# A change to a kernel

A Trainium2 kernel in raw Bass. Each change is traced through the code before it is run; then its result is given, and at the end why.

## The inputs

From the reference program:

~~~python
kernel_name = 'mk_audio_tower_d1_tok_audfeat1024_r4_1b0c00'
~~~

The reference program's inputs, by name, type and shape:

~~~text
x: float32 [16, 375, 256]
L0_tok_W: float32 [256, 768]
L0_tok_b: float32 [256]
L0_attn_Wi: float32 [768, 256]
L0_attn_conv_w: float32 [384, 1, 4]
L0_attn_conv_b: float32 [384]
L0_attn_Wg: float32 [768, 384]
L0_attn_bg: float32 [768]
L0_attn_forget_base: float32 [384]
L0_attn_Wo: float32 [256, 384]
L0_ffn_w1: float32 [1024, 256]
L0_ffn_b1: float32 [1024]
L0_ffn_w2: float32 [256, 1024]
L0_ffn_b2: float32 [256]
~~~

## The kernel

This version passes the check below. Parts that the changes do not touch are left out, as marked.

~~~python
from contextlib import ExitStack
import concourse.bass as bass
from concourse import mybir
ALU = mybir.AluOpType
ACT = mybir.ActivationFunctionType
F32 = mybir.dt.float32
F32R = mybir.dt.float32r
P = 128
NSEQ = 16
T_IN = 375
DIM = 256
SHIFTS = (0, 3, 6)
T = T_IN - SHIFTS[-1]
TP = T + 1
TT = 123
NT = T // TT
KX = DIM // P
HID = 384
KH = HID // P
FF = 1024
KF = FF // P
# ... lines 22 to 24 left out
NJ = len(SHIFTS) * KX
LN_EPS = 1e-5
BETA_EPS = 1e-6
GATE_C = -8.0
S_CONVW, S_CONVB, S_BG, S_BASE, S_B1 = 0, 12, 15, 21, 24
S_COLS = 32
SP_STEPS = 20
BANK_FG = (7, 0, 1, 5, 6, 4)
BANK_T2 = (2, 3)
BANK_TOK = (7, 0, 1)
BANK_E = (5, 6, 4, 2, 3, 1, 5, 6)
# ... lines 36 to 41 stand in the diff
BANK_E_LAST = (6, 4, 1, 2, 3, 5, 6, 4)
BANK_FFN_LAST = {-2: (2, 3, 5), -1: (7, 0, 1)}
BANK_U = (7, 0, 1)
BANK_GATE = (2, 3, 4)
GATE_ORDER = (2, 0, 1)
BANK_ATT = (5, 6, 4)
BANK_FFN = 2
def need(eng, sem, value):
    if isinstance(value, int) and value <= 0:
        return
    eng.wait_ge(sem, value)
def parts(n):
    return LAST_PART if at(n, NSEQ - 1) else PART
def e_banks(n):
    return BANK_E_NEXT_LAST if at(n, NSEQ - 2) else BANK_E_LAST if at(n, NSEQ - 1) else BANK_E
def at(i, k):
    return isinstance(i, int) and i == k
def tower(nc, xT, wtokT, wiT, wgT, woT, w1T, w2T, params, rows, out):
    with ExitStack() as ctx:
        def sb(name, shape, dt=F32):
            return ctx.enter_context(nc.sbuf_tensor(name, shape, dt))
        def sem(name):
            return ctx.enter_context(nc.semaphore(name))
        ps = ctx.enter_context(nc.psum_tensor("ps", [P, 8, 512], F32))
        tok_wh, tok_wl = sb("tok_wh", [P, NJ, DIM], F32R), sb("tok_wl", [P, NJ, DIM], F32R)
        wi_h, wi_l = sb("wi_h", [P, KX, 2 * HID], F32R), sb("wi_l", [P, KX, 2 * HID], F32R)
        wg_h, wg_l = sb("wg_h", [P, KH, 2 * HID], F32R), sb("wg_l", [P, KH, 2 * HID], F32R)
        wo_h, wo_l = sb("wo_h", [P, KH, DIM], F32R), sb("wo_l", [P, KH, DIM], F32R)
        w1_sign = sb("w1_sign", [P, KX, FF], F32R)
        w2_sign = sb("w2_sign", [P, KF, DIM], F32R)
        stage_a, stage_b = sb("stage_a", [P, 2048]), sb("stage_b", [P, 2048])
        par = sb("par", [P, S_COLS])
        row = sb("row", [P, 2, DIM])
        alpha1 = sb("alpha1", [P, KF])
        alpha2 = sb("alpha2", [P, DIM])
# ... lines 77 to 80 left out
        ones = sb("ones", [P, P])
# ... lines 82 to 98 left out
        u_h, u_l = sb("u_h", [P, KH, TP], F32R), sb("u_l", [P, KH, TP], F32R)
        x1_h, x1_l = (u[:, :, :].rearrange("p a b -> p (a b)")[:, 0:KX * T_IN].rearrange("p (a b) -> p a b", a=KX)
                      for u in (u_h, u_l))
        gate = sb("gate", [P, 2, KH, T])
        decay = sb("decay", [P, KH, T])
        beta = sb("beta", [P, KH, T])
        state = sb("state", [P, KH, T])
        y_h, y_l = sb("y_h", [P, KH, T], F32R), sb("y_l", [P, KH, T], F32R)
        g = sb("g", [P, KF, T])
        stage_c = g[:, :, :].rearrange("p a b -> p (a b)")[:, 0:KH * 2 * HID]
        g_h, g_l = sb("g_h", [P, KF, T], F32R), sb("g_l", [P, KF, T], F32R)
        in_x = [sem("in_x0"), sem("in_x1")]
        in_tok = [sem("in_tok0"), sem("in_tok1")]
        in_wi, in_wg, in_wo = sem("in_wi"), sem("in_wg"), sem("in_wo")
        in_w1, in_w2, in_par, in_row = sem("in_w1"), sem("in_w2"), sem("in_par"), sem("in_row")
        out_stored = [sem("out_stored0"), sem("out_stored1")]
        consts_ready, ident_zero, ident_ready, pads_ready = (
# ... lines 116 to 122 stand in the diff
        tok_done, h_ready = sem("tok_done"), sem("h_ready")
        bn_ready = [sem("bn_ready1"), sem("bn_ready2")]
        sums_ready, terms_ready = [sem("sums1"), sem("sums2")], [sem("terms1"), sem("terms2")]
        veps_ready, rstd_ready = [sem("veps1"), sem("veps2")], [sem("rstd1"), sem("rstd2")]
        xn1_ready, t1_done, xa_hi, xa_lo = sem("xn1_ready"), sem("t1_done"), sem("xa_hi"), sem("xa_lo")
        gi_done = sem("gi_done")
        tap0_ready, taps, u_hi, u_lo = sem("tap0_ready"), sem("taps"), sem("u_hi"), sem("u_lo")
        gate_ready = sem("gate_ready")
        fg_done, tanh_ready = sem("fg_done"), sem("tanh_ready")
        decay_ready, sq_ready, ln_ready, beta_ready = (
            sem("decay_ready"), sem("sq_ready"), sem("ln_ready"), sem("beta_ready"))
        v_ready, xt_ready, scanned, y_ready, y_hi, y_lo = (
            sem("v_ready"), sem("xt_ready"), sem("scanned"), sem("y_ready"), sem("y_hi"), sem("y_lo"))
        att_done, h2_ready = sem("att_done"), sem("h2_ready")
        xn2_ready, t2_done, xb_hi, xb_lo = sem("xn2_ready"), sem("t2_done"), sem("xb_hi"), sem("xb_lo")
        ff1_done, g_ready, g_hi, g_lo = sem("ff1_done"), sem("g_ready"), sem("g_hi"), sem("g_lo")
        ffn_done, ffn_scaled, outb_ready, out_ready = (
            sem("ffn_done"), sem("ffn_scaled"), sem("outb_ready"), sem("out_ready"))
        def raw(a):
            return a.bitcast(F32)
# ... lines 143 to 158 left out
        def _(sp_eng):
            def load(n, p):
                need(sp_eng, x_split, n - 1)
                sp_eng.dma_start(x_raw[:, p], xT[n]).then_inc(in_x[p], 16)
            def store(n, p):
                need(sp_eng, out_ready, n + 1)
                sp_eng.dma_start(out[n], outb[0:TT, p]).then_inc(out_stored[p], 16)
            def store_tiles(n, p):
                for t in range(NT):
                    sp_eng.wait_ge(out_ready, n + 1 + t)
                    sp_eng.dma_start(out[n][:, t], outb[0:TT, p, t]).then_inc(out_stored[p], 16)
            load(0, 0)
            for k in (0, 1):
                cols = slice(k * NJ // 2 * DIM, (k + 1) * NJ // 2 * DIM)
                sp_eng.dma_start(stage_a[:, cols], wtokT[:, cols]).then_inc(in_tok[k], 16)
            sp_eng.dma_start(stage_b[:, 0:KX * 2 * HID], wiT).then_inc(in_wi, 16)
            load(1, 1)
            sp_eng.dma_start(stage_c[:, :], wgT).then_inc(in_wg, 16)
            sp_eng.wait_ge(w_hi, 2)
            sp_eng.wait_ge(w_lo, 2)
# ... lines 179 to 187 stand in the diff
                if exists(i - 1):
                    store(i - 1, 1 - p)
            steps(sp_eng, body)
            store_tiles(NSEQ - 1, (NSEQ - 1) % 2)
            sp_eng.wait_ge(out_stored[0], 16 * (NSEQ // 2))
            sp_eng.wait_ge(out_stored[1], 16 * (NSEQ // 2 - 1 + NT))
        @block.gpsimd
        def _(pool):
            pool.memset(ident[:, :], 0.0).then_inc(ident_zero, 1)
            pool.memset(ones[:, :], 1.0).then_inc(consts_ready, 1)
            pool.memset(mhalf[:, :], -0.5).then_inc(consts_ready, 1)
            pool.memset(ln_bias[:, :], 0.25 * (1.0 + BETA_EPS)).then_inc(consts_ready, 1)
            for padded in (xa_h, xa_l, xb_h, xb_l):
                pool.memset(raw(padded[:, :, T:TP]), 0.0).then_inc(pads_ready, 1)
# ... lines 202 to 204 left out
            pool.wait_ge(consts_ready, 3)
            def split_x(n, p):
                pool.wait_ge(x_hi, n + 1)
                hi, lo = (x1_h, x1_l) if at(n, 1) else (x_h[:, :, :], x_l[:, :, :])
                pool.tensor_tensor(lo, x_raw[:, p], raw(hi), ALU.subtract).then_inc(x_split, 1)
# ... lines 210 to 213 left out
            def residual(n, p):
                rsqrt(n, 1)
                if not at(n, 0) and not at(n, 1):
                    pool.wait_ge(out_stored[p], 8 * (n - p))
# ... lines 218 to 246 stand in the diff
            def finish(n, p):
                pool.wait_ge(outb_ready, n + 1)
                pool.wait_ge(ffn_scaled, n + 1)
                pool.tensor_tensor(outb[0:TT, p], outb[0:TT, p], ffn_s[0:TT], ALU.add).then_inc(out_ready, 1)
            def wg_low(k):
                pool.wait_ge(w_hi, 4)
                pool.tensor_tensor(wg_l[:, k], stage_c[:, k * 2 * HID:(k + 1) * 2 * HID], raw(wg_h[:, k]),
                                   ALU.subtract).then_inc(wg_lo, 1)
# ... lines 255 to 259 left out
            wg_low(2)
            pool.wait_ge(tok_done, 6)
# ... lines 262 to 267 stand in the diff
        def _(act):
            act.dma_start(par[:, :], params).then_inc(in_par, 16)
            act.dma_start(row[:, :, :], rows.partition_broadcast(P)).then_inc(in_row, 16)
            act.wait_ge(sp_step, 2)
            act.activation(sp[:, 2], sp[:, 1], ACT.Exp, scale=-1.0).then_inc(sp_exp, 1)
# ... lines 273 to 281 stand in the diff
                    need(act, tok_done, 3 * n)
                dst = x1_h if at(n, 1) else x_h[:, :, :]
                act.activation(dst, x_raw[:, p], ACT.Copy).then_inc(x_hi, 1)
# ... lines 285 to 289 left out
            hi_part(wi_h[:, :, :].rearrange("p a b -> p (a b)"), stage_b[:, 0:KX * 2 * HID], in_wi)
            hi_part(wg_h[:, :, :].rearrange("p a b -> p (a b)"), stage_c[:, :], in_wg)
            def xa_parts(n, banks):
                for c in range(KX):
                    act.wait_ge(t1_done, 2 * n + c + 1)
                    if c == 0:
                        need(act, gi_done, 6 * n)
                    act.activation(xa_h[:, c, 0:T], ps[:, banks[c], 0:T], ACT.Copy).then_inc(xa_hi, 1)
            def last_tap(n, chunks=range(KH)):
                for c in chunks:
                    act.wait_ge(gi_done, 6 * n + c + 1)
                    if c == 0:
                        need(act, v_ready, n)
                        need(act, u_lo, 3 * n)
# ... lines 304 to 317 stand in the diff
                for m in ms:
                    act.wait_ge(fg_done, 6 * n + m + 1)
                    if m == 0:
                        need(act, scanned, 3 * n)
                    if m == KH:
                        need(act, y_lo, n)
                    dst = decay[:, m] if m < KH else state[:, m - KH]
                    act.activation(dst, ps[:, BANK_FG[m], 0:T], ACT.Tanh, scale=0.5,
                                   bias=half_bg[:, m:m + 1]).then_inc(tanh_ready, 1)
            def xb_parts(n, banks=BANK_T2):
                for c in range(KX):
                    act.wait_ge(t2_done, 2 * n + c + 1)
                    if c == 0:
                        need(act, ff1_done, 8 * n)
                    act.activation(xb_h[:, c, 0:T], ps[:, banks[c], 0:T], ACT.Copy).then_inc(xb_hi, 1)
            def decays(n):
                act.preload_act_table_set("natural_log_exp_and_others")
                for c in range(KH):
                    if at(n, 0):
                        last_tap(1, [c])
                    act.wait_ge(tanh_ready, 6 * n + c + 1)
# ... lines 339 to 351 stand in the diff
                act.wait_ge(ln_ready, n + 1)
                act.activation(beta[:, :, :], beta[:, :, :], ACT.Exp, scale=0.5).then_inc(beta_ready, 1)
            def ffn_gelu(n, half, chunks=None):
                for c in chunks or range(*parts(n)[half]):
                    act.wait_ge(ff1_done, 8 * n + c + 1)
                    if c == parts(n)[half][0]:
                        need(act, g_lo, 2 * n if at(n, NSEQ - 1) else 2 * n - 1 + half)
                    act.activation(g[:, c], ps[:, e_banks(n)[c], 0:T], ACT.Gelu, scale=alpha1[:, c:c + 1],
                                   bias=par[:, S_B1 + c:S_B1 + c + 1]).then_inc(g_ready, 1)
            def ffn_hi(n, half):
                a, b = parts(n)[half]
                act.wait_ge(g_ready, 8 * n + b)
                need(act, ffn_done, n)
                act.activation(g_h[:, a:b], g[:, a:b],
# ... lines 366 to 371 left out
            def y_part(n):
                act.wait_ge(y_ready, n + 1)
                need(act, att_done, 3 * n)
                act.activation(y_h[:, :, :], state[:, :, :], ACT.Copy).then_inc(y_hi, 1)
# ... lines 376 to 394 stand in the diff
                decays(n)
                act.preload_act_table_set("gelu_and_others")
                gates_tanh(n, range(KH, 2 * KH))
                ffn_gelu(n - 1, 0, range(0, 3))
                y_part_chunk(n, 0)
                ffn_gelu(n - 1, 0, range(3, 4))
                y_part_chunk(n, 1)
                ffn_gelu(n - 1, 0, range(4, 6))
                y_part_chunk(n, 2)
                ffn_hi(n - 1, 0)
                ffn_gelu(n - 1, 1)
                ffn_hi(n - 1, 1)
            def body(i, p):
                if at(i, 0):
                    return first(i, p)
                if at(i, NSEQ - 1):
# ... lines 411 to 417 stand in the diff
                    act.wait_ge(alpha_ready, 1)
                else:
                    xb_parts(i - 1)
                    decays(i)
# ... lines 422 to 433 stand in the diff
            steps(act, body)
            n = NSEQ - 1
            xb_parts(n, BANK_T2_LAST)
            for part in range(len(parts(n))):
                ffn_gelu(n, part)
                ffn_hi(n, part)
        @block.vector
        def _(dve):
            step = [0]
            def sp_op(ins):
                step[0] += 1
                ins.then_inc(sp_step, 1)
# ... lines 446 to 451 left out
            def softplus():
# ... lines 453 to 458 left out
                for k in range(last, 0, -1):
                    src = sp[:, 4] if k < last else sp[:, 5]
                    if k == last:
                        ins = dve.memset(sp[:, 5], 0.0)
                        ins.then_inc(sp_step, 1)
                        step[0] += 1
                        dve.wait_ge(sp_step, step[0])
                    sp_op(dve.scalar_tensor_tensor(out=sp[:, 4], in0=src, scalar=1.0 / (2 * k + 1), in1=sp[:, 3],
                                                   op0=ALU.add, op1=ALU.mult))
                sp_op(dve.scalar_tensor_tensor(out=sp[:, 4], in0=sp[:, 4], scalar=1.0, in1=sp[:, 2],
                                               op0=ALU.add, op1=ALU.mult))
                sp_op(dve.tensor_scalar(sp[:, 0], base, 0.0, 0.5 * GATE_C, ALU.max, ALU.mult))
                sp_op(dve.scalar_tensor_tensor(out=decay_c[:, :], in0=sp[:, 4], scalar=GATE_C, in1=sp[:, 0],
                                               op0=ALU.mult, op1=ALU.add))
                assert step[0] == SP_STEPS
            def lo_part(k, dst, src, hi):
                dve.wait_ge(w_hi, k)
                dve.tensor_tensor(dst, src, raw(hi), ALU.subtract).then_inc(w_lo, 1)
            def flat(a):
                return a[:, :, :].rearrange("p a b -> p (a b)")
            for k in (0, 1):
# ... lines 480 to 491 stand in the diff
                    if t == 0:
                        need(dve, outb_ready, n - 1)
                    dve.tensor_tensor(h[0:TT, p, t], ps[0:TT, BANK_TOK[t], 0:DIM], row[0:TT, 0],
                                      ALU.add).then_inc(h_ready, 1)
                    dve.wait_ge(h_ready, 3 * n + t + 1)
                    dve.bn_stats(stats[0][0:TT, t], h[0:TT, p, t]).then_inc(bn_ready[0], 1)
            def moments(n, which):
                st, mo = stats[which][0:TT], moment[which]
                dve.wait_ge(bn_ready[which], 3 * n + 3)
                dve.tensor_tensor(mo[0:TT, :, 0:2], st[:, :, 1:3], st[:, :, 4:6], ALU.add).then_inc(sums_ready[which], 1)
                dve.tensor_tensor(mo[0:TT, :, 2], st[:, :, 1], st[:, :, 4], ALU.subtract).then_inc(sums_ready[which], 1)
                dve.wait_ge(sums_ready[which], 2 * n + 2)
                dve.tensor_scalar(mo[0:TT, :, 3], mo[0:TT, :, 1], 1.0 / DIM, LN_EPS, ALU.mult,
                                  ALU.add).then_inc(terms_ready[which], 1)
                dve.scalar_tensor_tensor(out=mo[0:TT, :, 4], in0=mo[0:TT, :, 2], scalar=0.25, in1=mo[0:TT, :, 2],
                                         op0=ALU.mult, op1=ALU.mult).then_inc(terms_ready[which], 1)
                dve.tensor_scalar(mean[which][0:TT, :], mo[0:TT, :, 0], 0.5, None, ALU.mult).then_inc(
                    terms_ready[which], 1)
                dve.wait_ge(terms_ready[which], 3 * n + 3)
                dve.tensor_tensor(var_eps[which][0:TT, :], mo[0:TT, :, 3], mo[0:TT, :, 4], ALU.add).then_inc(
                    veps_ready[which], 1)
            def norm(n, p, which, xn, ready, transposed):
                dve.wait_ge(rstd_ready[which], n + 1)
                need(dve, transposed, 2 * n)
                for t in range(NT):
                    dve.tensor_scalar(xn[0:TT, t], h[0:TT, p, t], mean[which][0:TT, t:t + 1],
                                      rstd[which][0:TT, t:t + 1], ALU.subtract, ALU.mult).then_inc(ready, 1)
            def xa_low(n, banks):
                for c in range(KX):
                    dve.wait_ge(xa_hi, 2 * n + c + 1)
                    dve.tensor_tensor(xa_l[:, c, 0:T], ps[:, banks[c], 0:T], raw(xa_h[:, c, 0:T]),
                                      ALU.subtract).then_inc(xa_lo, 1)
# ... lines 524 to 531 left out
            def tap(c, d):
                w = S_CONVW + TAPS * c + 3 - d
                dve.scalar_tensor_tensor(out=uc[:, c, d:T], in0=ps[:, BANK_U[c], 0:T - d],
                                         scalar=par[:, w:w + 1], in1=uc[:, c, d:T],
# ... lines 536 to 549 stand in the diff
                dve.wait_ge(tanh_ready, 6 * n + 6)
                dve.scalar_tensor_tensor(out=state[:, :, :], in0=state[:, :, :], scalar=1.0, in1=uc[:, :, :],
                                         op0=ALU.add, op1=ALU.mult).then_inc(v_ready, 1)
            def xb_low(n, banks=BANK_T2):
                for c in range(KX):
                    dve.wait_ge(xb_hi, 2 * n + c + 1)
                    dve.tensor_tensor(xb_l[:, c, 0:T], ps[:, banks[c], 0:T], raw(xb_h[:, c, 0:T]),
                                      ALU.subtract).then_inc(xb_lo, 1)
            def scale_input(n, a=0, b=KH):
# ... lines 559 to 561 left out
                ins = dve.tensor_tensor(state[:, a:b], state[:, a:b], beta[:, a:b], ALU.mult)
                if b == KH:
                    ins.then_inc(xt_ready, 1)
            def recur(n, chunks=range(KH)):
                dve.wait_ge(xt_ready, n + 1)
                for c in chunks:
                    dve.tensor_tensor_scan(state[:, c], decay[:, c], state[:, c], 0.0, ALU.mult,
                                           ALU.add).then_inc(scanned, 1)
            def gated(n, p):
                dve.wait_ge(scanned, 3 * n + 3)
                dve.wait_ge(gate_ready, 3 * n + 3)
                dve.tensor_tensor(state[:, :, :], state[:, :, :], gate[:, p], ALU.mult).then_inc(y_ready, 1)
            def y_low(n):
                dve.wait_ge(y_hi, n + 1)
                dve.tensor_tensor(y_l[:, :, :], state[:, :, :], raw(y_h[:, :, :]), ALU.subtract).then_inc(y_lo, 1)
            def ffn_low(n, half):
                a, b = parts(n)[half]
                dve.wait_ge(g_hi, 2 * n + half + 1)
                dve.tensor_tensor(g_l[:, a:b], g[:, a:b], raw(g_h[:, a:b]), ALU.subtract).then_inc(g_lo, 1)
            def add_att(n, p):
                banks = BANK_ATT_LAST if at(n, NSEQ - 1) else BANK_ATT
                for t in range(NT):
                    dve.wait_ge(att_done, 3 * n + t + 1)
                    dve.tensor_tensor(h[0:TT, p, t], h[0:TT, p, t], ps[0:TT, banks[t], 0:DIM],
                                      ALU.add).then_inc(h2_ready, 1)
                for t in range(NT):
                    dve.wait_ge(h2_ready, 3 * n + t + 1)
                    dve.bn_stats(stats[1][0:TT, t], h[0:TT, p, t]).then_inc(bn_ready[1], 1)
                moments(n, 1)
            def scale_ffn(n):
                dve.wait_ge(ffn_done, n + 1)
                need(dve, out_ready, n)
                for t in range(NT):
                    ins = dve.tensor_tensor(ffn_s[0:TT, t], ffn_tile(n, t), alpha2[0:TT, :], ALU.mult)
                ins.then_inc(ffn_scaled, 1)
# ... lines 597 to 599 left out
            norm(0, 0, 0, xn1, xn1_ready, t1_done)
            add_tok(1, 1)
# ... lines 602 to 622 stand in the diff
                    dve.wait_ge(decay_ready, 3 * n + c + 1)
                    ins = dve.tensor_tensor(beta[:, c], decay[:, c], decay[:, c], ALU.mult)
                ins.then_inc(sq_ready, 1)
                xb_low(n - 1)
                def input_chunk(c):
                    dve.wait_ge(tanh_ready, 6 * n + KH + c + 1)
                    dve.scalar_tensor_tensor(out=state[:, c], in0=state[:, c], scalar=1.0, in1=uc[:, c],
                                             op0=ALU.add, op1=ALU.mult).then_inc(v_ready, 1)
                def scale_chunk(c):
# ... lines 632 to 634 left out
                    dve.tensor_tensor(state[:, c], state[:, c], beta[:, c], ALU.mult).then_inc(xt_ready, 1)
                def scan_chunk(c):
                    dve.wait_ge(xt_ready, n + 1 + c)
                    dve.tensor_tensor_scan(state[:, c], decay[:, c], state[:, c], 0.0, ALU.mult,
                                           ALU.add).then_inc(scanned, 1)
                def gated_chunk(c):
                    dve.wait_ge(scanned, 3 * n + 1 + c)
                    if c == 0:
                        dve.wait_ge(gate_ready, 3 * n + 3)
                    dve.tensor_tensor(state[:, c], state[:, c], gate[:, p, c], ALU.mult).then_inc(y_ready, 1)
                def low_chunk(c):
                    dve.wait_ge(y_hi, n + 1 + c)
                    dve.tensor_tensor(y_l[:, c], state[:, c], raw(y_h[:, c]), ALU.subtract).then_inc(y_lo, 1)
# ... lines 648 to 667 left out
            def body(i, p):
# ... lines 669 to 673 left out
                if at(i, 1):
                    add_att(0, 0)
                    norm(0, 0, 1, xn2, xn2_ready, t2_done)
# ... lines 677 to 685 stand in the diff
                moments(i + 1, 0)
                scale_input(i, 0, 2)
                norm(i + 1, 1 - p, 0, xn1, xn1_ready, t1_done)
                scale_input(i, 2, 3)
                recur(i, range(0, 1))
# ... lines 691 to 705 stand in the diff
                scale_ffn(i - 1)
            steps(dve, body)
# ... lines 708 to 714 left out
            for t in range(NT):
                dve.wait_ge(ffn_done, n + 1 + t)
                dve.tensor_tensor(ffn_s[0:TT, t], ffn_tile(n, t), alpha2[0:TT, :],
                                  ALU.mult).then_inc(ffn_scaled, 1)
                dve.wait_ge(ffn_scaled, n + 1 + t)
                dve.tensor_tensor(outb[0:TT, p, t], outb[0:TT, p, t], ffn_s[0:TT, t], ALU.add).then_inc(out_ready, 1)
        @block.tensor
        def _(pe):
            def split_product(acc, pairs, first=True, last=True):
                for k, (a, b) in enumerate(pairs):
                    ins = pe.matmul(acc, a, b, start=(first and k == 0), stop=(last and k == len(pairs) - 1))
                return ins
            def A(n):
                pe.wait_ge(x_split, n + 1)
                xs = (x1_h, x1_l) if at(n, 1) else (x_h, x_l)
                for t in range(NT):
                    if at(n, 1):
                        pe.wait_ge(h_ready, t + 1)
                    else:
                        need(pe, tanh_ready, 6 * (n - 1) + t + 1)
                    for j in range(NJ):
                        if at(n, 0) and t == 0 and j % (NJ // 2) == 0:
                            pe.wait_ge(w_lo, 1 + 2 * j // NJ)
                        f0 = t * TT + SHIFTS[j // KX]
                        xh, xl = (x[:, j % KX, f0:f0 + TT] for x in xs)
                        ins = split_product(ps[0:TT, BANK_TOK[t], 0:DIM],
                                            [(xh, tok_wh[:, j]), (xh, tok_wl[:, j]), (xl, tok_wh[:, j])],
                                            j == 0, j == NJ - 1)
                    ins.then_inc(tok_done, 1)
            def transposes(n, xn, ready, banks, done):
                for t in range(NT):
                    pe.wait_ge(ready, 3 * n + t + 1)
                    for c in range(KX):
                        ins = pe.transpose(ps[:, banks[c], t * TT:(t + 1) * TT], xn[0:TT, t, c * P:(c + 1) * P],
                                           ident[0:TT, 0:TT])
                        if t == NT - 1:
                            ins.then_inc(done, 1)
            def B(n, prev):
                for m in range(2 * KH):
                    held = {2: 5, 3: 3, 4: 4, 5: 2}
                    if exists(prev) and m in held:
                        pe.wait_ge(g_ready, 8 * prev + held[m] + 1)
                    if at(n, 0) and m < KH:
                        pe.wait_ge(h_ready, NT + m + 1)
                    if at(n, 1) and m in (0, 1, 2, 5):
                        pe.wait_ge(tanh_ready, m + 1)
                    bank = BANK_U[m] if m < KH else BANK_GATE[m - KH]
                    f0 = HID + m * P if m < KH else (m - KH) * P
                    for k in range(KX):
                        wh, wl = wi_h[:, k, f0:f0 + P], wi_l[:, k, f0:f0 + P]
                        if m == 0:
                            pe.wait_ge(xa_lo, 2 * n + k + 1)
# ... lines 767 to 787 stand in the diff
                for t in range(NT):
                    if at(n, 0):
                        pe.wait_ge(tanh_ready, 6 + KH + t + 1)
                    elif at(n, NSEQ - 1):
                        pe.wait_ge(g_ready, 8 * prev + t + 1)
                    elif t < 2:
                        pe.wait_ge(g_ready, 8 * prev + 7 + t)
                    else:
                        pe.wait_ge(gate_ready, 3 * (n + 1) + 1)
                    for k in range(KH):
# ... lines 798 to 800 left out
                        ins = split_product(ps[0:TT, banks[t], 0:DIM],
                                            [(yh, wo_h[:, k]), (yh, wo_l[:, k]), (yl, wo_h[:, k])],
                                            k == 0, k == KH - 1)
# ... lines 804 to 811 stand in the diff
                            pe.wait_ge(tanh_ready, 6 * (n + 1) + held[c])
                    elif c < 3 and exists(n + 1):
                        pe.wait_ge(tanh_ready, 6 * (n + 1) + 4 + c)
# ... lines 815 to 820 left out
                    for k in range(KX):
                        if c == 0:
                            pe.wait_ge(xb_lo, 2 * n + k + 1)
                        w = w1_sign[:, k, c * P:(c + 1) * P]
                        ins = split_product(ps[:, e_banks(n)[c], 0:TP], [(w, xb_h[:, k]), (w, xb_l[:, k])],
                                            k == 0, k == KX - 1)
                    ins.then_inc(ff1_done, 1)
            def ffn_pairs(t, a, b):
                return [(gp[:, c, t * TT:(t + 1) * TT], w2_sign[:, c]) for c in range(a, b) for gp in (g_h, g_l)]
# ... lines 830 to 837 stand in the diff
                            pe.wait_ge(g_lo, 2 * n + k + 1)
                        ins = split_product(ffn_tile(n, t), ffn_pairs(t, a, b), a == 0, b == KF)
                ins.then_inc(ffn_done, 1)
            def F_last(n):
                for k, (a, b) in enumerate(parts(n)):
                    pe.wait_ge(g_lo, 2 * n + k + 1)
                    for t in range(NT):
                        if at(n, NSEQ - 2) and k == 0 and t == 2:
                            pe.wait_ge(g_ready, 8 * n + 6)
                        ins = split_product(ffn_tile(n, t), ffn_pairs(t, a, b), a == 0, b == KF)
                        if b == KF and (t == NT - 1 or at(n, NSEQ - 1)):
                            ins.then_inc(ffn_done, 1)
# ... lines 850 to 855 left out
            B(0, -1)
            pe.wait_ge(wg_lo, KH)
# ... lines 858 to 892 stand in the diff
                    A(i + 1)
                E(i - 1, 0)
# ... lines 895 to 905 stand in the diff
            n = NSEQ - 1
            transposes(n, xn2, xn2_ready, BANK_T2_LAST, t2_done)
# ... lines 908 to 913 left out
def kernel(x, L0_tok_W, L0_tok_b, L0_attn_Wi, L0_attn_conv_w, L0_attn_conv_b, L0_attn_Wg, L0_attn_bg,
# ... lines 915 to 918 left out
    def cols(v):
        return np.asarray(v).reshape(-1, P).T
# ... lines 921 to 939 left out
~~~

## The check

Each version is built for the chip and then run in the instruction-level simulator with its race detector on. The run must end, and the outputs must be finite and agree with the reference within bounds. A version can fail by a data race, a semaphore race, a deadlock, NaN or inf, wrong values, a read of memory that it has not written, or a refusal by the build. The simulator fills memory that was never written with NaN and refuses most reads of bytes that still belong to an earlier tile. The race detector takes semaphore waits and drains, with what follows from them, as order. Queue order serves between TensorE's matmuls and transposes, except in the row-tile case below; on another engine it does not order a compute instruction's write after an earlier compute instruction's read, whatever the distance. It also counts as data races, when nothing orders them, two engines on one PSUM bank and 32-partition quadrant, reads included; two matmuls from different row tiles of one tiling mode into one bank and quadrant; and two Pool instructions in which different Q7 cores both read or both write the same 16 partitions, the cores being counted from each operand's start partition. A wait on an engine's compute instruction covers its earlier compute instructions. Most reads of SBUF or PSUM bytes last written under another tensor's name are refused, padding included.

## Change 1, to the kernel above

~~~diff
--- before.py
+++ after.py
@@ -36,6 +36,7 @@
 BANK_T1 = (7, 0)
 BANK_T1_FIRST = (5, 6)
 BANK_T1_SECOND = (2, 3)
+BANK_ALPHA = (2, 3)
 BANK_E_NEXT_LAST = (7, 0, 1, 2, 3, 5, 6, 4)
 BANK_ATT_LAST = (7, 0, 1)
 BANK_T2_LAST = (7, 0)
@@ -116,7 +117,7 @@
             sem("consts_ready"), sem("ident_zero"), sem("ident_ready"), sem("pads_ready"))
         w_hi, w_lo, wg_lo = sem("w_hi"), sem("w_lo"), sem("wg_lo")
         sp_step, sp_exp = sem("sp_step"), sem("sp_exp")
-        sign_part, signs_ready = sem("sign_part"), sem("signs_ready")
+        sign_part, signs_ready, w2_step = sem("sign_part"), sem("signs_ready"), sem("w2_step")
         folded = sem("folded")
         abs_ready, alpha_sum, alpha_ready = sem("abs_ready"), sem("alpha_sum"), sem("alpha_ready")
         x_hi, x_split = sem("x_hi"), sem("x_split")
@@ -179,9 +180,9 @@
             sp_eng.dma_start(stage_a[:, :], w1T).then_inc(in_w1, 16)
             sp_eng.wait_ge(w_hi, 4)
             sp_eng.wait_ge(w_lo, 3)
+            sp_eng.dma_start(stage_b[:, :], w2T).then_inc(in_w2, 16)
             sp_eng.wait_ge(wg_lo, KH)
             sp_eng.dma_start(stage_c[:, 0:KH * DIM], woT).then_inc(in_wo, 16)
-            sp_eng.dma_start(stage_b[:, :], w2T).then_inc(in_w2, 16)
             def body(i, p):
                 if exists(i + 2):
                     load(i + 2, p)
@@ -218,29 +219,36 @@
                 for t in range(NT):
                     ins = pool.tensor_tensor(outb[0:TT, p, t], h[0:TT, p, t], row[0:TT, 1], ALU.add)
                 ins.then_inc(outb_ready, 1)
-            folds = []
-            def fold(k, stage, columns):
-                pool.wait_ge(abs_ready, k + 1)
-                half = KX * FF // 2
-                while half >= columns:
-                    pool.tensor_tensor(stage[:, 0:half], stage[:, 0:half], stage[:, half:2 * half],
+            def w2_signs():
+                flat_sign = w2_sign[:, :, :].rearrange("p a b -> p (a b)")
+                positive = g_h[:, :, :].rearrange("p a b -> p (a b)")[:, 0:KF * DIM]
+                pool.wait_ge(in_w2, 16)
+                pool.tensor_scalar(flat_sign, stage_b[:, :], 0.0, None, ALU.is_lt).then_inc(w2_step, 1)
+                pool.tensor_scalar(positive, stage_b[:, :], 0.0, None, ALU.is_gt).then_inc(w2_step, 1)
+                pool.wait_ge(w2_step, 2)
+                pool.tensor_tensor(flat_sign, raw(positive), raw(flat_sign), ALU.subtract).then_inc(w2_step, 1)
+                pool.wait_ge(w2_step, 3)
+                pool.tensor_tensor(stage_b[:, :], stage_b[:, :], raw(flat_sign), ALU.mult).then_inc(w2_step, 1)
+                pool.wait_ge(w2_step, 4)
+            def fold_w2():
+                half = KF * DIM // 2
+                for k in range(3):
+                    pool.tensor_tensor(stage_b[:, 0:half], stage_b[:, 0:half], stage_b[:, half:2 * half],
                                        ALU.add).then_inc(folded, 1)
-                    folds.append(half)
-                    if half > columns:
-                        pool.wait_ge(folded, len(folds))
+                    pool.wait_ge(folded, k + 1)
                     half //= 2
+            def fold_w1():
+                pool.wait_ge(abs_ready, 1)
+                pool.tensor_tensor(stage_a[:, 0:FF], stage_a[:, 0:FF], stage_a[:, FF:2 * FF],
+                                   ALU.add).then_inc(folded, 1)
             def body(i, p):
                 if at(i, 1):
                     residual(0, 0)
                 if exists(i + 1) and not at(i, 0):
                     rsqrt(i + 1, 0)
-                if at(i, 1):
-                    fold(1, stage_b, DIM)
                 if exists(i + 2):
                     split_x(i + 2, p)
-                if at(i, 0):
-                    fold(0, stage_a, FF)
-                else:
+                if not at(i, 0):
                     residual(i, p)
                 if exists(i - 1):
                     finish(i - 1, 1 - p)
@@ -262,6 +270,9 @@
             for padded in (u_h, u_l):
                 pool.memset(raw(padded[:, :, T:TP]), 0.0).then_inc(pads_ready, 1)
             rsqrt(1, 0)
+            w2_signs()
+            fold_w2()
+            fold_w1()
             pool.wait_ge(in_row, 16)
             steps(pool, body)
         @block.scalar
@@ -273,9 +284,9 @@
             def hi_part(dst, src, arrived):
                 act.wait_ge(arrived, 16)
                 act.activation(dst, src, ACT.Copy).then_inc(w_hi, 1)
-            def magnitudes(k, stage):
-                act.wait_ge(signs_ready, k + 1)
-                act.activation(stage[:, :], stage[:, :], ACT.Abs).then_inc(abs_ready, 1)
+            def w1_magnitudes():
+                act.wait_ge(signs_ready, 1)
+                act.activation(stage_a[:, :], stage_a[:, :], ACT.Abs).then_inc(abs_ready, 1)
             def x_part(n, p):
                 act.wait_ge(in_x[p], 8 * (n - p) + 16)
                 if not at(n, 1):
@@ -304,14 +315,14 @@
                     act.activation(uc[:, c], ps[:, BANK_U[c], 0:T], ACT.Identity,
                                    scale=par[:, S_CONVW + TAPS * c + 3:S_CONVW + TAPS * c + 4],
                                    bias=par[:, S_CONVB + c:S_CONVB + c + 1]).then_inc(tap0_ready, 1)
-            def gate_gelu(n, p):
+            def gate_gelu(n, p, chunks=GATE_ORDER):
                 act.wait_ge(gi_done, 6 * n + 2 * KH)
                 need(act, y_ready, n - 1)
-                for c in GATE_ORDER:
+                for c in chunks:
                     act.activation(gate[:, p, c], ps[:, BANK_GATE[c], 0:T], ACT.Gelu).then_inc(gate_ready, 1)
-            def u_parts(n):
+            def u_parts(n, chunks=range(KH)):
                 need(act, fg_done, 6 * n)
-                for c in range(KH):
+                for c in chunks:
                     act.wait_ge(taps, 9 * n + 3 * (c + 1) if at(n, 0) or at(n, 1) else 9 * n + 6 + c + 1)
                     act.activation(u_h[:, c, 0:T], uc[:, c], ACT.Copy).then_inc(u_hi, 1)
             def gates_tanh(n, ms=range(2 * KH)):
@@ -339,13 +350,15 @@
                     act.activation(decay[:, c], decay[:, c], ACT.Exp, scale=decay_c[:, c:c + 1],
                                    bias=decay_c[:, c:c + 1]).then_inc(decay_ready, 1)
                 if at(n, 0):
-                    u_parts(1)
+                    u_parts(1, range(0, 2))
                 if at(n, NSEQ - 1):
                     xb_parts(n - 1)
                 else:
                     act.wait_ge(decay_ready, 3 * n + 3)
                     need(act, xt_ready, n)
                     act.activation(beta[:, :, :], decay[:, :, :], ACT.Square).then_inc(sq_ready, 1)
+                if at(n, 0):
+                    u_parts(1, range(2, 3))
                 act.wait_ge(sq_ready, n + 1)
                 act.activation(beta[:, :, :], beta[:, :, :], ACT.Ln, scale=-0.25,
                                bias=ln_bias[:, 0:1]).then_inc(ln_ready, 1)
@@ -376,19 +389,19 @@
             act.wait_ge(in_par, 16)
             xa_parts(0, BANK_T1_FIRST)
             last_tap(0)
+            u_parts(0)
             gate_gelu(0, 0)
-            u_parts(0)
             hi_part(wo_h[:, :, :].rearrange("p a b -> p (a b)"), stage_c[:, 0:KH * DIM], in_wo)
             def first(i, p):
                 gates_tanh(0, range(KH))
                 xa_parts(1, BANK_T1_SECOND)
+                w1_magnitudes()
                 gates_tanh(0, range(KH, 2 * KH))
                 act.wait_ge(sp_step, SP_STEPS)
                 decays(0)
                 gate_gelu(1, 1)
                 y_part(0)
                 x_part(2, 0)
-                magnitudes(0, stage_a)
             def last(i, p):
                 n = NSEQ - 1
                 gates_tanh(n, range(KH))
@@ -411,7 +424,6 @@
                     return last(i, p)
                 gates_tanh(i)
                 if at(i, 1):
-                    magnitudes(1, stage_b)
                     decays(i)
                     xb_parts(i - 1)
                     act.wait_ge(w_lo, 4)
@@ -422,12 +434,13 @@
                 ffn_gelu(i - 1, 0, range(0, 3))
                 xa_parts(i + 1, BANK_T1)
                 ffn_gelu(i - 1, 0, range(3, 6))
+                ffn_gelu(i - 1, 1)
+                y_part(i)
                 ffn_hi(i - 1, 0)
-                y_part(i)
-                ffn_gelu(i - 1, 1)
+                gate_gelu(i + 1, 1 - p, GATE_ORDER[:1])
                 last_tap(i + 1)
                 ffn_hi(i - 1, 1)
-                gate_gelu(i + 1, 1 - p)
+                gate_gelu(i + 1, 1 - p, GATE_ORDER[1:])
                 if exists(i + 2):
                     x_part(i + 2, p)
                 u_parts(i + 1)
@@ -480,12 +493,12 @@
                 js = slice(k * NJ // 2, (k + 1) * NJ // 2)
                 lo_part(k + 1, tok_wl[:, js], tok_raw[:, js], tok_wh[:, js])
             lo_part(3, flat(wi_l), stage_b[:, 0:KX * 2 * HID], flat(wi_h))
-            def signs(k, dst, stage, arrived):
-                dve.wait_ge(arrived, 16)
-                dve.tensor_scalar(dst, stage, 0.0, None, ALU.is_lt).then_inc(sign_part, 1)
-                dve.wait_ge(sign_part, k)
-                dve.scalar_tensor_tensor(out=dst, in0=stage, scalar=0.0, in1=raw(dst), op0=ALU.is_gt,
-                                         op1=ALU.subtract).then_inc(signs_ready, 1)
+            def w1_signs():
+                dve.wait_ge(in_w1, 16)
+                dve.tensor_scalar(flat(w1_sign), stage_a[:, :], 0.0, None, ALU.is_lt).then_inc(sign_part, 1)
+                dve.wait_ge(sign_part, 1)
+                dve.scalar_tensor_tensor(out=flat(w1_sign), in0=stage_a[:, :], scalar=0.0, in1=raw(flat(w1_sign)),
+                                         op0=ALU.is_gt, op1=ALU.subtract).then_inc(signs_ready, 1)
             def add_tok(n, p):
                 for t in range(NT):
                     dve.wait_ge(tok_done, 3 * n + t + 1)
@@ -536,14 +549,17 @@
                                          op0=ALU.mult, op1=ALU.add).then_inc(taps, 1)
             def conv_by_chunk(n):
                 for c in range(KH):
+                    if c == 2:
+                        u_low(n, [0])
                     for d in range(1, TAPS):
                         if d == 1:
                             dve.wait_ge(tap0_ready, 3 * n + c + 1)
                         else:
                             dve.wait_ge(taps, 9 * n + 3 * c + d - 1)
                         tap(c, d)
-            def u_low(n):
-                for c in range(KH):
+                u_low(n, [1, 2])
+            def u_low(n, chunks=range(KH)):
+                for c in chunks:
                     dve.wait_ge(u_hi, 3 * n + c + 1)
                     dve.tensor_tensor(u_l[:, c, 0:T], uc[:, c], raw(u_h[:, c, 0:T]), ALU.subtract).then_inc(u_lo, 1)
             def input_term(n):
@@ -602,21 +618,24 @@
             xa_low(0, BANK_T1_FIRST)
             moments(1, 0)
             conv_by_chunk(0)
-            u_low(0)
             norm(1, 1, 0, xn1, xn1_ready, t1_done)
+            w1_signs()
+            xa_low(1, BANK_T1_SECOND)
             softplus()
             lo_part(5, flat(wo_l), stage_c[:, 0:KH * DIM], flat(wo_h))
             def first(i, p):
-                xa_low(1, BANK_T1_SECOND)
-                signs(1, flat(w1_sign), stage_a[:, :], in_w1)
                 input_term(0)
                 conv_by_chunk(1)
-                u_low(1)
                 scale_input(0)
                 recur(0)
                 gated(0, 0)
                 y_low(0)
-                signs(2, flat(w2_sign), stage_b[:, :], in_w2)
+                dve.wait_ge(alpha_sum, 1)
+                dve.tensor_scalar(alpha1[:, :], ps[:, BANK_ALPHA[0], 0:2 * KF:2], 1.0 / DIM, None,
+                                  ALU.mult).then_inc(alpha_ready, 1)
+                dve.wait_ge(alpha_sum, 2)
+                dve.tensor_scalar(alpha2[:, :], ps[:, BANK_ALPHA[1], 0:DIM], 1.0 / FF, None,
+                                  ALU.mult).then_inc(alpha_ready, 1)
             def last(i, p):
                 n = NSEQ - 1
                 for c in range(KH):
@@ -677,9 +696,6 @@
                     dve.wait_ge(xn2_ready, NT)
                     add_tok(2, 0)
                     xb_low(0)
-                    dve.wait_ge(alpha_sum, 1)
-                    dve.tensor_scalar(alpha1[:, :], ps[:, BANK_ATT[2], 0:2 * KF:2], 1.0 / DIM, None,
-                                      ALU.mult).then_inc(alpha_ready, 1)
                 else:
                     xb_low(i - 1)
                     add_tok(i + 1, 1 - p)
@@ -691,15 +707,11 @@
                 xa_low(i + 1, BANK_T1)
                 recur(i, range(1, KH))
                 gated(i, p)
+                y_low(i)
                 ffn_low(i - 1, 0)
-                y_low(i)
                 conv(i + 1, (1,))
                 ffn_low(i - 1, 1)
                 conv(i + 1, (2, 3))
-                if at(i, 1):
-                    dve.wait_ge(alpha_sum, 2)
-                    dve.tensor_scalar(alpha2[:, :], ps[:, BANK_FFN + 1, 0:DIM], 1.0 / FF, None,
-                                      ALU.mult).then_inc(alpha_ready, 1)
                 u_low(i + 1)
                 add_att(i, p)
                 norm(i, p, 1, xn2, xn2_ready, t2_done)
@@ -767,21 +779,37 @@
                         ins = split_product(ps[:, bank, 0:TP], [(wh, xa_h[:, k]), (wl, xa_h[:, k]), (wh, xa_l[:, k])],
                                             k == 0, k == KX - 1)
                     ins.then_inc(gi_done, 1)
-            def C(n, ms=range(2 * KH)):
-                for m in ms:
-                    if at(n, 1):
+            def gate_part(n, m, k):
+                wh, wl = wg_h[:, k, m * P:(m + 1) * P], wg_l[:, k, m * P:(m + 1) * P]
+                return split_product(ps[:, BANK_FG[m], 0:TP], [(wh, u_h[:, k]), (wl, u_h[:, k]), (wh, u_l[:, k])],
+                                     k == 0, k == KH - 1)
+            def C_forget(n):
+                if at(n, 0) or at(n, 1):
+                    for k in range(KH):
+                        pe.wait_ge(u_lo, 3 * n + k + 1)
+                        for m in range(KH):
+                            if k == KH - 1:
+                                gate_part(n, m, k).then_inc(fg_done, 1)
+                            else:
+                                gate_part(n, m, k)
+                    return
+                for m in range(KH):
+                    for k in range(KH):
+                        if m == 0:
+                            pe.wait_ge(u_lo, 3 * n + k + 1)
+                        ins = gate_part(n, m, k)
+                    ins.then_inc(fg_done, 1)
+            def C_input(n):
+                for m in range(KH, 2 * KH):
+                    if at(n, 0):
+                        pe.wait_ge(xa_lo, 2)
+                    elif at(n, 1):
                         if m == 2 * KH - 1:
                             pe.wait_ge(gate_ready, 4)
-                    elif m >= KH and not at(n, 0):
-                        need(pe, h2_ready, 3 * (n - 1) + (m - KH) + 1)
-                    if at(n, 0) and m == KH:
-                        pe.wait_ge(xa_lo, 2)
+                    else:
+                        pe.wait_ge(h2_ready, 3 * (n - 1) + (m - KH) + 1)
                     for k in range(KH):
-                        wh, wl = wg_h[:, k, m * P:(m + 1) * P], wg_l[:, k, m * P:(m + 1) * P]
-                        if m == 0:
-                            pe.wait_ge(u_lo, 3 * n + k + 1)
-                        ins = split_product(ps[:, BANK_FG[m], 0:TP], [(wh, u_h[:, k]), (wl, u_h[:, k]), (wh, u_l[:, k])],
-                                            k == 0, k == KH - 1)
+                        ins = gate_part(n, m, k)
                     ins.then_inc(fg_done, 1)
             def D(n, prev):
                 banks = BANK_ATT_LAST if at(n, NSEQ - 1) else BANK_ATT
@@ -804,8 +832,6 @@
                     ins.then_inc(att_done, 1)
             def E(n, half):
                 for c in range(*parts(n)[half]):
-                    if at(n, 0) and c == 2:
-                        pe.wait_ge(alpha_ready, 1)
                     if at(n, NSEQ - 2):
                         held = {0: 1, 1: 2, 2: 3, 5: 4, 6: 5, 7: 6}
                         if c in held:
@@ -830,8 +856,6 @@
             def F(n):
                 if exists(n + 2):
                     pe.wait_ge(gate_ready, 3 * (n + 2) + 3)
-                if at(n, 0):
-                    pe.wait_ge(alpha_ready, 2)
                 for t in range(NT):
                     for k, (a, b) in enumerate(parts(n)):
                         if t == 0:
@@ -858,35 +882,39 @@
             pe.wait_ge(pads_ready, 6)
             def body(i, p):
                 if at(i, 0):
-                    C(0, range(KH))
+                    C_forget(0)
                     pe.wait_ge(gate_ready, 3)
                     transposes(1, xn1, xn1_ready, BANK_T1_SECOND, t1_done)
-                    C(0, range(KH, 2 * KH))
+                    C_input(0)
                     B(1, -1)
                     return
                 if at(i, NSEQ - 1):
-                    C(i, range(KH))
+                    C_forget(i)
                     pe.wait_ge(ffn_scaled, i - 1)
                     transposes(i - 1, xn2, xn2_ready, BANK_T2, t2_done)
-                    C(i, range(KH, 2 * KH))
+                    C_input(i)
                     E(i - 1, 0)
                     E(i - 1, 1)
                     D(i, i - 1)
                     F_last(i - 1)
                     return
-                C(i)
+                C_forget(i)
+                C_input(i)
                 if at(i, 1):
+                    pe.wait_ge(consts_ready, 3)
+                    pe.wait_ge(folded, 4)
+                    pe.wait_ge(gate_ready, 6)
+                    for c in range(KF):
+                        ins = pe.matmul(ps[:, BANK_ALPHA[0], 2 * c:2 * c + 2], stage_a[:, c * P:(c + 1) * P],
+                                        ones[:, 0:2], start=True, stop=True)
+                    ins.then_inc(alpha_sum, 1)
+                    pe.matmul(ps[:, BANK_ALPHA[1], 0:DIM], ones[:, :], stage_b[:, 0:DIM], start=True,
+                              stop=True).then_inc(alpha_sum, 1)
                     pe.wait_ge(w_lo, 4)
                     D(0, -1)
                     A(2)
+                    pe.wait_ge(alpha_ready, 2)
                     transposes(0, xn2, xn2_ready, BANK_T2, t2_done)
-                    pe.wait_ge(consts_ready, 3)
-                    pe.wait_ge(folded, 1)
-                    pe.wait_ge(h2_ready, 3)
-                    for c in range(KF):
-                        ins = pe.matmul(ps[:, BANK_ATT[2], 2 * c:2 * c + 2], stage_a[:, c * P:(c + 1) * P],
-                                        ones[:, 0:2], start=True, stop=True)
-                    ins.then_inc(alpha_sum, 1)
                 else:
                     pe.wait_ge(ffn_scaled, i - 1)
                     transposes(i - 1, xn2, xn2_ready, BANK_T2, t2_done)
@@ -895,11 +923,6 @@
                 transposes(i + 1, xn1, xn1_ready, BANK_T1, t1_done)
                 E(i - 1, 1)
                 B(i + 1, i - 1)
-                if at(i, 1):
-                    pe.wait_ge(folded, 4)
-                    pe.wait_ge(gate_ready, 3 * (i + 1) + 3)
-                    pe.matmul(ps[:, BANK_FFN + 1, 0:DIM], ones[:, :], stage_b[:, 0:DIM], start=True,
-                              stop=True).then_inc(alpha_sum, 1)
                 D(i, i - 1)
                 F(i - 1)
             steps(pe, body)
~~~

### Trace

1. Hunks in order.
   - Adds `BANK_ALPHA = (2, 3)` and semaphore `w2_step`.
   - SP: the w2T load into `stage_b` moves ahead of `wait_ge(wg_lo, KH)`.
   - Pool: `w2_signs`, `fold_w2` and `fold_w1` replace `fold`. They touch `stage_b`, `w2_sign`, `g_h` scratch, `stage_a`, `w2_step` and `folded`, and run before the steps.
   - ACT: `w1_magnitudes` on `stage_a`; `gate_gelu` and `u_parts` take chunks; `u_parts(1)` is split around Square; `u_parts(0)` goes ahead of `gate_gelu(0, 0)`; the order in the middle body changes.
   - DVE: `w1_signs` before `softplus`; `conv_by_chunk` now holds `u_low`, chunk 0 ahead of the taps of chunk 2; alpha1 and alpha2 move to the end of `first`; `y_low` goes before `ffn_low`.
   - PE: C becomes `C_forget` and `C_input`, with k outermost for n = 0 and 1; the alpha matmuls move after `C_input(1)` into banks 2 and 3; the old alpha waits in E and F go.

2. SP load of `stage_b`. The earlier readers of the wi data are ACT's hi part (third `w_hi`) and DVE's `lo_part(3)` (third `w_lo`). `wait_ge(w_hi, 4)` and `wait_ge(w_lo, 3)` both precede the DMA. `stage_c` still has its `wg_lo` wait. No trouble arises there.

3. Pool's w2 signs. `g_h` holds 8·369 = 2952 elements a partition and the scratch takes 2048, so it fits. Both compares precede `wait_ge(w2_step, 2)`, the subtract is waited at 3 and the multiply at 4. The result is (x>0) − (x<0), and the multiply gives |x|. All operands are SBUF, legal for Pool. The folds run 1024, 512, 256 with waits on `folded` 1, 2, 3; `fold_w1` makes it 4. Could ACT overwrite `g_h` too early? `ffn_hi(0, 0)` follows ACT's `wait_ge(alpha_ready, 1)`, which follows `alpha_sum` 1, which follows PE's `wait_ge(folded, 4)`. That chain orders it.

4. Does the startup deadlock? Pool's `fold_w1` needs `abs_ready` 1, from ACT after `xa_parts(1)`. That needs `t1_done`, hence `xn1_ready` of n = 1, hence `rstd_ready[0]` 2, which Pool's `rsqrt(1, 0)` gives before `w2_signs`. `signs_ready` needs `in_w1`, which SP issues after `w_hi` 2 and `w_lo` 2, both early. DVE's `w1_signs` precedes `xa_low(1)`, and ACT's `xa_parts(1)` precedes its magnitudes, so neither holds the other up. The queue moves.

5. Alpha matmuls. PE waits `gate_ready` 6, so ACT has finished reading gate banks 2 and 3 of n = 1. `C_input(1)` uses banks 5, 6, 4. `stage_a` and `stage_b` are covered by `folded` 4, and `ones` by `consts_ready`. DVE at the end of `first` waits `alpha_sum` 1 and 2. For PE to get there it needs `u_lo` 6, `gate_ready` 4 and `gate_ready` 6. `u_lo` 6 comes from `conv_by_chunk(1)`, earlier on DVE, and the gates come from ACT's `gate_gelu(1, 1)`, whose `need(y_ready, 0)` is skipped. No cycle. `transposes(0, xn2, …, BANK_T2)` overwrites banks 2 and 3 after `wait_ge(alpha_ready, 2)`. The removed waits in E and F are covered by this one, and alpha1 reaches ACT through its own wait.

6. `u_parts(0)` ahead of `gate_gelu(0, 0)`. `u_h` shares its bytes with `x1_h`, which `A(1)` reads. `last_tap(0)` waits `gi_done` 3, and `B(0)` at m = 2 waits `h_ready` 6, which DVE raises only after `tok_done` 6. So `A(1)` has finished with those bytes before the write.

7. `conv_by_chunk(0)` against ACT. DVE runs chunk 0 (taps 1–3) and chunk 1 (taps 4–6), then at c = 2 `u_low(0, [0])` waits `u_hi` 1. ACT issues that after `wait_ge(taps, 3)`. Then chunk 2 (taps 7–9), then `u_low(0, [1, 2])` with `u_hi` 2 and 3. For n = 1, `u_parts(1, range(0, 2))` waits taps 12 and 15, already issued before DVE's wait on `u_hi` 4. Chunk 2 waits 18, after its taps. No deadlock here.

8. Now PE's side of that early `u_lo`. In `C_forget(0)`:
   - k = 0: `pe.wait_ge(u_lo, 1)`, then `for m in range(KH)`, calling `gate_part` for m = 0, 1, 2;
   - `gate_part` writes `ps[:, BANK_FG[m], 0:TP]`, and `BANK_FG` starts (7, 0, 1), so m = 2 writes bank 1 with start true.

   `BANK_U` is (7, 0, 1) as well, and `tap(c, d)` reads `ps[:, BANK_U[c], 0:T - d]`, so chunk 2 reads bank 1. Is anything holding the m = 2 write until those taps are done?

9. `u_lo` becomes 1 when `u_low(0, [0])` completes. On DVE that instruction stands before the three taps of chunk 2. A wait on it covers the earlier DVE work, namely the taps of chunks 0 and 1, so banks 7 and 0 are safe. It does not cover taps 7, 8 and 9, which come later. The next PE wait, `u_lo` 2, comes only after all three k = 0 parts have been issued, m = 2 included.

10. Other orders that might cover it. ACT's `last_tap(0)` read of bank 1 precedes `u_hi` 1, so ACT is ordered. Before `C_forget(0)` the printed waits are `wait_ge(wg_lo, KH)` and `wait_ge(pads_ready, 6)`. Both come from Pool work tied to `w_hi` and `tok_done`, and neither follows DVE's taps of chunk 2. Earlier PE waits in `B(0)` concern `h_ready` and `xa_lo`, which precede `conv_by_chunk(0)` on DVE. In the other direction, the taps wait only on `tap0_ready` and `taps`. So a TensorE write and VectorE reads of the same addresses in bank 1, in all four quadrants, have no order. The Trainium skill's PSUM page says that a TensorE write and a VectorE read of one bank and quadrant collide, and that the hardware does not arbitrate.

11. The old code differed here: `u_low(0)` ran after all nine taps, so `u_lo` 1 implied that banks 7, 0 and 1 had been read. The same hole exists at n = 1: `u_lo` 4 precedes taps 16 to 18, while PE may write bank 1 at k = 0, m = 2. ACT's `last_tap(1, [2])` is done by then, since `u_parts(1)` follows it.

12. Might values go wrong as well? If the k = 0 product for m = 2 lands before a tap reads, `uc[:, 2]` takes a wrong tap. Six products in banks 7 and 0 come first, so timing decides, but the lack of order does not depend on timing.

13. Remaining places, briefly. k outermost keeps three accumulation groups open, in three different banks, so no `first_mm` clears another group's bits. In the middle body `y_part(i)` waits `y_ready`. DVE's `gated` and `y_low` now precede `ffn_low(i - 1, 0)`, so ACT's placing of `ffn_hi(0)` after `y_part` matches. `gate_gelu` split as (2) and (0, 1) keeps the totals of `gate_ready`, and D's wait on `3 * (n + 1) + 1` is met by the first chunk.

14. Weighing: startup has no cycle, the scratch and alpha chains are ordered, and operands look legal. The k = 0, m = 2 matmul of `C_forget(0)` against the chunk 2 taps in PSUM bank 1 is unordered on every schedule and is met in the first sequence. The forecast is a data race report, ahead of any comparison of values.

Verdict before the run: it fails with a data race (chance of passing: 3 in 100).

### Result

The version failed with a data race.

~~~text
PsumBankConflict: PSUM bank conflict (core 0): PE WRITE(ps) and the earlier DVE READ(ps) both use PSUM bank 1, partitions 0-31, and nothing orders them: the earlier instruction is DVE instruction #43 and engine PE is only synchronized with DVE instructions through #42.
Prior Instruction I-1038 : DVE TensorScalarPtr wait:S[tap0_ready]>=3 out=[dt.float32@uc_set+739:[[1107, 128], [1, 368]]] in=[dt.float32@ps_set+512:[[4096, 128], [1, 368]], dt.float32@par_set+10:[[32, 128], [1, 1]], dt.float32@uc_set+739:[[1107, 128], [1, 368]]] op0=AluOpType.mult reverse0=False op1=AluOpType.add reverse1=False apply_transpose=False is_tensor_scalar_addr=False is_scalar_tensor_tensor=True is_tensor_tensor_scan=False negate_second_output=False  update:S[taps]++1
Current Instruction I-1985 :  PE Matmult out=[dt.float32@ps_set+512:[[4096, 128], [1, 370]]] in=[dt.float32r@u_h_set:[[1110, 128], [1, 370]], dt.float32r@wg_h_set+256:[[2304, 128], [1, 128]]] start_tensor_calc=True stop_tensor_calc=False tile_size=(128, 128) tile_position=(0, 0) 
~~~

## Trying a fix

Steps 8 to 11 found it. PE I-1985 is the k = 0, m = 2 product; DVE I-1038, #43, is a chunk 2 tap in PSUM bank 1, while `u_lo` covers DVE only through #42. PE must wait for tap 9n + 9, at n = 1 too; `taps` names exactly these reads and keeps the early start.

~~~diff
--- before.py
+++ after.py
@@ -789,4 +789,6 @@
                         pe.wait_ge(u_lo, 3 * n + k + 1)
                         for m in range(KH):
+                            if k == 0 and m == KH - 1:
+                                pe.wait_ge(taps, 9 * n + 9)
                             if k == KH - 1:
                                 gate_part(n, m, k).then_inc(fg_done, 1)
~~~

The wait for 9 or 18 `taps` puts the first bank 1 write after the last chunk 2 tap; banks 7 and 0 were already covered. Those taps need earlier `gi_done` products and ACT's `u_hi`, none of it later PE work, so no cycle appears. The next sequence's taps need a later B, so its increments follow the wait. The remaining risk is a fault in the reordered startup that this report hid. Chance of passing: 88 in 100.

The patched version passed the check.

The pass bears out the cause: the wait on `taps` 9n + 9 orders bank 1 for n = 0 and 1. It cures the fault and gives up only the overlap of the k = 0, m = 2 part with chunk 2's taps; parts m = 0 and 1 still start early, and the k = 1 parts behind it already waited for `u_lo` 3n + 2, which DVE raises after those taps. The n = 1 wait was not tested alone, and the patched version was not run on a chip.

## Why change 1 failed

The deciding rule is the Trainium skill's PSUM page and the check's: a TensorE write and a VectorE read of one bank and quadrant need an order.

In the earlier kernel `u_low(0)` followed all nine taps, and m = 0 took `u_lo` 3 before m = 2 was written.

On a chip (not run) an overlap would raise the collision error and spoil reads, and an early matmul would overwrite the tap's input. The PSUM page settles the hazard; timing decides whether it strikes.

The trace in hindsight. Steps 8 to 10 decided it, and the run confirmed step 9's count. Step 10 is wrong that the taps wait only on `tap0_ready` and `taps`: those of chunk 2 also stand behind DVE's wait on `u_hi` 3n + 1. No product of `C_forget(n)` comes before that count, so the step's conclusion holds. Recounted and right: taps 7 to 9 and 16 to 18, six products ahead of m = 2, 2952 elements against 2048.

Step 4 takes `rstd_ready[0]` 2 from `rsqrt(1, 0)`, whose body is left out. The pass of the patched version settles, for the checker, the doubts on startup, Pool scratch and the alpha chain, which it keeps. The second hole, at n = 1 in step 11, follows from the code though the failing run stopped earlier; the patched version closes it with `taps` 18.

To carry over. When a producer's increment is moved ahead of part of its loop, or a consumer's loop is turned so that it starts on the first count, list each PSUM bank the consumer writes under that count and check that every earlier access of that bank and quadrant by another engine is ordered before the write, by that increment or by another wait.
